# A change to a kernel

A Trainium2 kernel in raw Bass for eight cores. Each change is traced through the code before it is run; then its result is given, and at the end why.

## The inputs

From the reference program:

~~~python
kernel_name = 'mk_recurrent_d1_jaxref_1024_0d6967'
def setup_inputs(seed: int = 0):
    np.random.seed(seed)
    _w = jnp.asarray
    def _L0_attn_setup():
        import jax, jax.numpy as jnp
        import numpy as np
        import math
        D_MODEL = 1024
        N_HEADS = 16
        D_HEAD = D_MODEL // N_HEADS
        DECAY_MAX = 0.99
        LN_EPS = 1e-05
        def _decay_mask(S):
            i = jnp.arange(S, dtype=jnp.float32)[:, None]
            j = jnp.arange(S, dtype=jnp.float32)[None, :]
            diff = i - j
            return jnp.where(diff >= 0, jnp.power(jnp.float32(DECAY_MAX), diff), 0.0)
        key = jax.random.key(seed)
        ks = jax.random.split(key, 12)
        B, S = (2, 2048)
        x = jax.random.normal(ks[0], (B, S, D_MODEL), dtype=jnp.float32)
        def w(k):
            return jax.random.normal(k, (D_MODEL, D_MODEL), dtype=jnp.float32) * 0.02
        return {'x': x, 'Wq': w(ks[1]), 'bq': jnp.zeros((D_MODEL,), jnp.float32), 'Wk': w(ks[2]), 'bk': jnp.zeros((D_MODEL,), jnp.float32), 'Wv': w(ks[3]), 'bv': jnp.zeros((D_MODEL,), jnp.float32), 'Wg': w(ks[4]), 'bg': jnp.zeros((D_MODEL,), jnp.float32), 'Wo': w(ks[5]), 'bo': jnp.zeros((D_MODEL,), jnp.float32), 'gamma': jnp.ones((D_MODEL,), jnp.float32), 'beta': jnp.zeros((D_MODEL,), jnp.float32)}
    _L0_attn_in = _L0_attn_setup()
    def _L0_ffn_setup():
        import jax, jax.numpy as jnp
        import numpy as np
        N_EMBD = 1024
        N_STATE = 4096
        key = jax.random.key(seed)
        k_x, k_w1, k_b1, k_w2, k_b2 = jax.random.split(key, 5)
        x = jax.random.normal(k_x, (4, 2048, N_EMBD), dtype=jnp.float32)
        w1 = jax.random.normal(k_w1, (N_EMBD, N_STATE), dtype=jnp.float32) * (1.0 / np.sqrt(N_EMBD))
        b1 = jax.random.normal(k_b1, (N_STATE,), dtype=jnp.float32) * 0.02
        w2 = jax.random.normal(k_w2, (N_STATE, N_EMBD), dtype=jnp.float32) * (1.0 / np.sqrt(N_STATE))
        b2 = jax.random.normal(k_b2, (N_EMBD,), dtype=jnp.float32) * 0.02
        return {'x': x, 'w1': w1, 'b1': b1, 'w2': w2, 'b2': b2}
    _L0_ffn_in = _L0_ffn_setup()
    _d = {
        "L0_attn_x": _L0_attn_in["x"],
        "L0_attn_Wq": _L0_attn_in["Wq"],
        "L0_attn_bq": _L0_attn_in["bq"],
        "L0_attn_Wk": _L0_attn_in["Wk"],
        "L0_attn_bk": _L0_attn_in["bk"],
        "L0_attn_Wv": _L0_attn_in["Wv"],
        "L0_attn_bv": _L0_attn_in["bv"],
        "L0_attn_Wg": _L0_attn_in["Wg"],
        "L0_attn_bg": _L0_attn_in["bg"],
        "L0_attn_Wo": _L0_attn_in["Wo"],
        "L0_attn_bo": _L0_attn_in["bo"],
        "L0_attn_gamma": _L0_attn_in["gamma"],
        "L0_attn_beta": _L0_attn_in["beta"],
        "L0_ffn_w1": _L0_ffn_in["w1"],
        "L0_ffn_b1": _L0_ffn_in["b1"],
        "L0_ffn_w2": _L0_ffn_in["w2"],
        "L0_ffn_b2": _L0_ffn_in["b2"],
    }
    _x0 = _d["L0_attn_x"]
    _d["L0_attn_x"] = jax.random.normal(jax.random.fold_in(jax.random.key(seed), 1), (2, 8192, 1024), dtype=_x0.dtype)
    del _x0
    return _d
~~~

## The kernel

This version passes the check below. Parts that the changes do not touch are left out, as marked.

~~~python
import numpy as np
import ml_dtypes
from contextlib import ExitStack
import concourse.bass as bass
import concourse.mybir as mybir
from concourse.bass_utils import run_bass_kernel_spmd
F32 = mybir.dt.float32
BF16 = mybir.dt.bfloat16
I32 = mybir.dt.int32
AF = mybir.ActivationFunctionType
ALU = mybir.AluOpType
D = 0.99
SEG = 2048
PRE = 3072
CH = 128
NC = SEG // CH
NPT = PRE // 128
NPP = NPT // 2
DM = 1024
NDM = DM // 128
# ... lines 21 to 23 left out
NDH = DFF // 128
EPS = 1e-5
# ... lines 26 to 32 stand in the diff
    xseg = nc.dram_tensor("xseg", [128, NC * DM], F32, kind="ExternalInput")
    xpre = nc.dram_tensor("xpre", [128, NPT * DM], F32, kind="ExternalInput")
# ... lines 35 to 37 left out
    Wv = nc.dram_tensor("Wv", [128, NDM * DM], F32, kind="ExternalInput")
    Wg = nc.dram_tensor("Wg", [128, NDM * DM], F32, kind="ExternalInput")
    Wo = nc.dram_tensor("Wo", [128, NDM * DM], F32, kind="ExternalInput")
    w1 = nc.dram_tensor("w1", [128, NDH * DM], F32, kind="ExternalInput")
    w2 = nc.dram_tensor("w2", [128, NDH * DM], F32, kind="ExternalInput")
    bkv = nc.dram_tensor("bkv", [128, 2 * DM], F32, kind="ExternalInput")
    bgb = nc.dram_tensor("bgb", [128, 3 * DM], F32, kind="ExternalInput")
    bob = nc.dram_tensor("bob", [128, DM], F32, kind="ExternalInput")
    b2b = nc.dram_tensor("b2b", [128, DM], F32, kind="ExternalInput")
    out = nc.dram_tensor("out", [SEG, DM], F32, kind="ExternalOutput")
    s_scr = nc.dram_tensor("s_scr", [SEG, DM], F32, kind="Internal")
    w1b = nc.dram_tensor("w1b", [128, 24 * DM], BF16, kind="Internal")
    w2b = nc.dram_tensor("w2b", [128, NDH * DM], BF16, kind="Internal")
    st = ExitStack()
    def SB(name, shape, dtype):
        return st.enter_context(nc.sbuf_tensor(name, shape, dtype))
    def PS(name, n):
        return st.enter_context(nc.psum_tensor(name, [128, n], F32))
    def SEM(name):
        return st.enter_context(nc.semaphore(name))
    W3 = SB("W3", [128, 24576], BF16)
    WGO = SB("WGO", [128, 16384], BF16)
    W1A = SB("W1A", [128, 8192], BF16)
    xnT = SB("xnT", [128, 16384], BF16)
    AB = SB("AB", [128, 16384], BF16)
    HB = SB("HB", [128, 16384], BF16)
    EB = SB("EB", [128, 5120], F32)
# ... lines 65 to 77 stand in the diff
    def Wk_(dm, c0, n): return W3[:, 8192 + 1024 * dm + c0:8192 + 1024 * dm + c0 + n]
    def Wq_(dm, c0, n): return W3[:, 16384 + 1024 * dm + c0:16384 + 1024 * dm + c0 + n]
    def Wg_(dm, c0, n): return WGO[:, 1024 * dm + c0:1024 * dm + c0 + n]
    def Wo_(dm, c0, n): return WGO[:, 8192 + 1024 * dm + c0:8192 + 1024 * dm + c0 + n]
    def XH(j, c0, n):
        if j < 8:
            return W3[:, 16384 + 1024 * j + c0:16384 + 1024 * j + c0 + n]
# ... lines 85 to 94 left out
    def xnT_(dm, t0, n):
        return xnT[:, 2048 * dm + t0:2048 * dm + t0 + n]
    xnT3 = xnT[:, :].rearrange("p (d n) -> p d n", n=2048)
    MS3 = W1A[:, :].rearrange("p (b n) -> p b n", n=1024)
    Qb = [AB[:, 0:1024], AB[:, 1024:2048]]
    Kt = [AB[:, 2048:3072], AB[:, 3072:4096]]
    Kpad = AB[:, 4096:6144]
    Kp4 = Kpad.rearrange("p (h two n) -> p h two n", two=2, n=128)
# ... lines 103 to 109 stand in the diff
    bvB = HB[:, 9216:10240]
    bgS = HB[:, 10240:12288].bitcast(F32)
    gmS = HB[:, 12288:14336].bitcast(F32)
    btS = HB[:, 14336:16384].bitcast(F32)
    tS = EB[:, 0:1024]
    sstg = EB[:, 1024:2048]
    As = EB[:, 2048:2560].bitcast(BF16)
# ... lines 117 to 121 left out
    boS = EB[:, 4096:5120]
    xpb = [HB[:, 4096:8192].bitcast(F32), AB[:, 0:4096].bitcast(F32),
# ... lines 124 to 133 left out
    ring = [PS("ring%d" % k, 512) for k in range(4)]
    psc = PS("psc", 1024)
    pR = PS("pR", 1024)
# ... lines 137 to 151 stand in the diff
    l_w1r, l_w2g, l_w2o, l_w2h = SEM("w1r_in"), SEM("w2g_in"), SEM("w2o_in"), SEM("w2h_in")
    l_ss = SEM("s_stored")
# ... lines 154 to 161 left out
    p_k, p_v, p_q, p_g = SEM("k_summed"), SEM("v_summed"), SEM("q_summed"), SEM("g_summed")
    p_o = SEM("o_summed")
    p_sc, p_pv = SEM("scores_summed"), SEM("retained_summed")
    p_su = SEM("su_summed")
# ... lines 166 to 171 stand in the diff
    d_pe = SEM("dve_prefix_evicted")
    d_zs, d_tp = SEM("z_ready"), SEM("tp_evicted")
    d_bk = SEM("bkd_ready")
    d_k, d_v, d_g = SEM("k_ready"), SEM("v_ready"), SEM("g_evicted")
    d_m = SEM("masked")
    d_su = SEM("state_ready")
    d_t, d_as = SEM("centred"), SEM("as_ready")
    d_z, d_u, d_w, d_o = SEM("z_evicted"), SEM("u_step"), SEM("w_step"), SEM("out_ready")
    a_xh = SEM("prefix_tiles")
    a_pe = SEM("act_prefix_evicted")
    a_xn, a_xt, a_at = SEM("xn_ready"), SEM("xnT_ready"), SEM("asT_ready")
    a_q, a_kt, a_sb, a_sig, a_o = (SEM("q_ready"), SEM("kpad_ready"), SEM("sbd_ready"),
                                   SEM("sigmoid_ready"), SEM("o_evicted"))
    a_h, a_th = SEM("gelu_ready"), SEM("tanh_ready")
    g_ms, g_mb = SEM("zeroed"), SEM("mb_ready")
    g_gg, g_gb, g_s = SEM("gg_ready"), SEM("gb_ready"), SEM("s_ready")
    def sp_prog(e):
# ... lines 189 to 216 stand in the diff
                e.wait_ge(g_s, o + 1)
                e.dma_start(out=s_scr[128 * o:128 * o + 128, :], in_=sstg).then_inc(l_ss, 16)
        e.wait_ge(d_as, NC)
        e.wait_ge(p_pv, 4 * NC)
        e.dma_start(out=AB[:, :], in_=w2b[:, 16384:32768]).then_inc(l_w2h, 16)
        e.wait_ge(p_o, 2 * NC)
        e.dma_start(out=WGO[:, 8192:16384], in_=w2b[:, 8192:16384]).then_inc(l_w2o, 16)
# ... lines 224 to 241 left out
        e.wait_ge(l_out[0], 16 * NC)
# ... lines 243 to 252 stand in the diff
        e.memset(Kp4[0:64, :, 1, :], 0.0).then_inc(g_ms, 1)
# ... lines 254 to 258 left out
                      mcol[:, :].unsqueeze(2).broadcast_to([128, NDM, 128])).then_inc(g_mb, 1)
# ... lines 260 to 289 stand in the diff
            nch[0] += 1
            ins.then_inc(d_ch, 1)
        def after_step():
            v.wait_ge(d_ch, nch[0])
        def bn(src, k):
            step(v.bn_stats(bnst[:, 12 * k:12 * k + 6], src[:, 0:512]))
            step(v.bn_stats(bnst[:, 12 * k + 6:12 * k + 12], src[:, 512:1024]))
            after_step()
            step(v.bn_aggr(mv[:, 2 * k:2 * k + 2], bnst[:, 12 * k:12 * k + 12]))
        def var_of(k, n):
            return mv[:, 2 * k:2 * (k + n)].rearrange("p (t two) -> p t two", two=2)[:, :, 1:2]
        def mean_of(k, n):
            return mv[:, 2 * k:2 * (k + n)].rearrange("p (t two) -> p t two", two=2)[:, :, 0:1]
        def rsqrt(cs):
# ... lines 304 to 307 left out
            step(v.tensor_scalar(nY.bitcast(I32)[:, cs], nY.bitcast(I32)[:, cs], MAGIC + 1,
                                 None, ALU.add))
            for _ in range(2):
                after_step()
                step(v.tensor_tensor(nT[:, cs], nY[:, cs], nY[:, cs], ALU.mult))
                after_step()
                step(v.scalar_tensor_tensor(nT[:, cs], nT[:, cs], -0.5, vE[:, cs],
                                            ALU.mult, ALU.mult))
                after_step()
# ... lines 317 to 342 stand in the diff
        v.tensor_copy(MS(1, 128, 448), bank[2][:, 0:448]).then_inc(d_pe, 1)
# ... lines 344 to 361 stand in the diff
        v.tensor_copy(MS3[:, 2:8, 128:256],
# ... lines 363 to 371 left out
        v.tensor_scalar(bkd, bkd, cS[:, C_KD:C_KD + 1], None, ALU.mult).then_inc(d_bk, 1)
        for ns in range(2):
            v.wait_ge(p_z, ns + 1)
            v.scalar_tensor_tensor(zS[:, 512 * ns:512 * ns + 512], bvB[:, 512 * ns:512 * ns + 512],
                                   cS[:, C_SUM:C_SUM + 1], bank[ns], ALU.mult, ALU.add
                                   ).then_inc(d_zs, 1)
        for n in range(NDM):
            at = 7 - n
            v.wait_ge(p_tp, n + 1)
            v.scalar_tensor_tensor(TP[at], bvB, mcol[:, at:at + 1], [psc, pR][n % 2][:, :],
                                   ALU.mult, ALU.add).then_inc(d_tp, 1)
        v.wait_ge(d_zs, 2)
# ... lines 384 to 389 left out
        def K(c):
            for ns in range(2):
                v.wait_ge(p_k, 2 * c + ns + 1)
                if c == 0:
                    v.wait_ge(d_bk, 1)
                if c >= 2:
                    v.wait_ge(p_su, 2 * (c - 1))
                v.scalar_tensor_tensor(Kt[c % 2][:, 512 * ns:512 * ns + 512],
                                       ring[slot(c, U_K0 + ns)][:, :], cS[:, C_KD:C_KD + 1],
                                       bkd[:, 512 * ns:512 * ns + 512], ALU.mult, ALU.add
                                       ).then_inc(d_k, 1)
        def V(c, ns):
            v.wait_ge(p_v, 2 * c + ns + 1)
            if c >= 2:
# ... lines 404 to 419 stand in the diff
                v.wait_ge(p_pv, 4 * a + b - 1)
            v.tensor_tensor(Pb[b % 2].rearrange("p (h n) -> p h n", n=128),
                            psc[:, 512 * (b % 2):512 * (b % 2) + 512].rearrange(
                                "p (h n) -> p h n", n=128),
# ... lines 424 to 436 stand in the diff
                v.wait_ge(p_su, 2 * a + 2)
                v.wait_ge(a_sb, 2 * a + 2)
                v.scalar_tensor_tensor(S3[r0:r0 + 64], S3[r0:r0 + 64], D128,
                                       psc3[r0:r0 + 64, :, r0:r0 + 64], ALU.mult, ALU.add
# ... lines 441 to 453 stand in the diff
        after_step()
        for hh in range(2):
            r0 = 64 * hh
            v.tensor_tensor(S3[r0:r0 + 64], S3[r0:r0 + 64], psc3[r0:r0 + 64, :, r0:r0 + 64],
# ... lines 458 to 491 stand in the diff
            z, th = zF[q % 2], thF[q % 2]
# ... lines 493 to 495 left out
            v.tensor_tensor(z, bank[4 + q % 4], b2S[:, c0:c0 + 512], ALU.add).then_inc(d_z, 1)
            v.wait_ge(a_th, q + 1)
            v.scalar_tensor_tensor(th, th, 1.0, z, ALU.add, ALU.mult).then_inc(d_u, 1)
            v.wait_ge(d_u, q + 1)
            v.wait_ge(l_s[q % 2], 16 * (q // 2 + 1))
            v.scalar_tensor_tensor(th, th, 0.5, sF[q % 2], ALU.mult, ALU.mult).then_inc(d_w, 1)
            v.wait_ge(d_w, q + 1)
            v.wait_ge(l_x[q % 2], 16 * (q // 2 + 1))
# ... lines 504 to 510 stand in the diff
                         scale=scA[:, NPT + c:NPT + c + 1]).then_inc(a_xn, 1)
        def xT(c):
            a.wait_ge(p_xt, c + 1)
            a.copy(xnT3[:, :, 128 * c:128 * c + 128],
                   ringb[slot(c - 1, U_XT)].rearrange("p (d n) -> p d n", n=128)
                   ).then_inc(a_xt, 1)
        def Q(c, half):
            a.wait_ge(p_q, 2 * c + half + 1)
            if c >= 2:
                a.wait_ge(p_pv, 4 * (c - 1))
            for f in range(4 * half, 4 * half + 4):
                k = a.activation(Qb[c % 2][:, 128 * f:128 * f + 128],
                                 ring[slot(c, U_Q0 + half)][:, 128 * (f % 4):128 * (f % 4) + 128],
                                 AF.Identity, bias=cS[:, C_BQ + f:C_BQ + f + 1])
            k.then_inc(a_q, 1)
        def KT(c):
            a.wait_ge(p_kt, c + 1)
            if c == 0:
                a.wait_ge(g_ms, 3)
            else:
                a.wait_ge(p_sc, 4 * c)
            src = ringb[slot(c, U_KT)].rearrange("p (h n) -> p h n", n=128)
            a.copy(Kp4[0:64, :, 0, :], src[0:64]).then_inc(a_kt, 1)
            a.copy(Kp4[64:128, :, 1, :], src[64:128]).then_inc(a_kt, 1)
# ... lines 535 to 543 left out
                             scale=D128).then_inc(a_sb, 1)
# ... lines 545 to 551 stand in the diff
            if o >= 1:
                a.wait_ge(p_o, 2 * o)
            a.copy(AsT, ringb[k]).then_inc(a_at, 1)
        def O(o, ns, k):
            a.wait_ge(p_o, 2 * o + ns + 1)
            if o >= 1 and ns == 0:
                a.wait_ge(l_ss, 16 * o)
            a.copy(sstg[:, 512 * ns:512 * ns + 512], ring[k][:, :]).then_inc(a_o, 1)
        def gelu(g, lt):
# ... lines 561 to 564 left out
            if k == 8:
                a.wait_ge(d_g, 2 * NC)
                a.wait_ge(g_gb, NC)
            a.activation(HB[:, 512 * lt:512 * lt + 512], ring[hslot(k)][:, :], AF.Gelu,
                         bias=cS[:, C_B1 + lt:C_B1 + lt + 1]).then_inc(a_h, 1)
        j = 0
        for nb in [2, 4, 4, 4, 4, 4, 2]:
            a.wait_ge(d_xs, j + nb)
            for k in range(nb):
                jt = j + k
                pr = jt // 2
                a.activation(XH(jt, 0, 1024),
                             xpb[pr % 5][:, 1024 * (jt % 2):1024 * (jt % 2) + 1024],
                             AF.Identity, bias=biA[:, jt:jt + 1], scale=scA[:, jt:jt + 1]
                             ).then_inc(a_xh, 1)
# ... lines 580 to 608 left out
               ).then_inc(a_pe, 1)
# ... lines 610 to 653 stand in the diff
            if g >= 1:
# ... lines 655 to 661 left out
    def pe_prog(t):
        def mm(o, l, r, start, stop):
            return t.matmul(o, l, r, start=start, stop=stop, skip_group_check=True)
        t.wait_ge(d_cb, 1)
        for j in range(NPT):
            t.wait_ge(a_xh, j + 1)
# ... lines 668 to 707 left out
        t.wait_ge(l_wv, 16)
        t.wait_ge(d_pe, 5)
        t.wait_ge(a_pe, 6)
        for ns in range(2):
# ... lines 712 to 722 left out
        def xT(c):
            t.wait_ge(a_xn, c + 1)
# ... lines 725 to 731 stand in the diff
                                ident)
            i.then_inc(p_xt, 1)
        for n in range(NDM):
# ... lines 735 to 746 left out
            if n == 4:
                xT(0)
        def K(c):
            t.wait_ge(a_xt, c + 1)
# ... lines 751 to 767 stand in the diff
            i.then_inc(p_v, 1)
# ... lines 769 to 794 stand in the diff
            t.wait_ge(d_k, 2 * c + 2)
            t.wait_ge(a_q, 2 * c + 1)
            k = ringb[slot(c, U_KT)]
            for hp in range(NP):
                i = t.transpose(k[:, 128 * hp:128 * hp + 128],
                                Kt[c % 2][:, 128 * hp:128 * hp + 128], ident)
            i.then_inc(p_kt, 1)
        def scores(a, b):
            if b == 0:
                t.wait_ge(a_q, 2 * a + 2)
                t.wait_ge(a_kt, 2 * a + 2)
                t.wait_ge(d_su, 2 * a + 2)
            elif b >= 2:
                t.wait_ge(d_m, 4 * a + b - 1)
            for h in range(4 * b, 4 * b + 4):
                c0 = 512 * (b % 2) + 128 * (h % 4)
                i = mm(psc[:, c0:c0 + 128], Kpad[:, 128 * h:128 * h + 128],
                       Qb[a % 2][:, 128 * (h // 2):128 * (h // 2) + 128], True, True)
            i.then_inc(p_sc, 1)
        def retained(a, b):
            if b == 0:
                t.wait_ge(a_sb, 2 * a + 2)
                t.wait_ge(d_v, 2 * a + 2)
                if a >= 1:
                    t.wait_ge(d_t, a)
# ... lines 820 to 827 left out
        def su(a):
            t.wait_ge(d_m, 4 * a + 4)
            for hp in range(NP):
                i = mm(psc[:, 128 * hp:128 * hp + 128], Kt[a % 2][:, 128 * hp:128 * hp + 128],
                       Vb[a % 2][:, 128 * hp:128 * hp + 128], True, True)
                if hp % 4 == 3:
                    i.then_inc(p_su, 1)
        def asT(o, k):
            t.wait_ge(d_as, o + 1)
            for dm in range(NDM):
                i = t.transpose(ringb[k][:, 128 * dm:128 * dm + 128],
                                As[:, 128 * dm:128 * dm + 128], ident)
            i.then_inc(p_at, 1)
        def O(o, ns, k):
            t.wait_ge(a_at, o + 1)
            if o == 0:
                t.wait_ge(l_wo, 16)
            for dm in range(NDM):
# ... lines 846 to 851 stand in the diff
            for at in range(NDM):
                i = mm(psc[:, 128 * hp:128 * hp + 128], Wk_(at, 128 * hp, 128),
                       TP[at][:, 128 * hp:128 * hp + 128], at == 0, at == NDM - 1)
        i.then_inc(p_s0, 1)
        V(0, 0)
# ... lines 857 to 896 stand in the diff
                       dm == 0, dm == NDM - 1)
# ... lines 898 to 946 stand in the diff
            H(0, lt)
        for g in range(NGF):
            if g >= 1:
                for lt in range(NDH):
                    t.wait_ge(a_h, 32 * g + lt - 3)
                    H(g, lt)
            else:
# ... lines 954 to 956 left out
                t.wait_ge(d_t, NC)
            for q in range(8 * g, 8 * g + 8):
# ... lines 959 to 961 left out
                for lt in range(NDH):
                    if q % 8 == 0:
                        t.wait_ge(a_h, 32 * g + lt + 1)
# ... lines 965 to 985 left out
def shared_inputs(inputs):
# ... lines 987 to 990 left out
    w1 = np.asarray(inputs["L0_ffn_w1"], f32).reshape(NDM, 128, NDH, 128)
    return dict(
        Wq=_pm(inputs["L0_attn_Wq"], NDM, DM),
        Wk=_pm(inputs["L0_attn_Wk"], NDM, DM),
        Wv=_pm(inputs["L0_attn_Wv"], NDM, DM),
        Wg=_pm(inputs["L0_attn_Wg"], NDM, DM),
        Wo=_pm(inputs["L0_attn_Wo"], NDM, DM),
        w1=np.ascontiguousarray(w1.transpose(1, 2, 0, 3).reshape(128, NDH * DM)),
        w2=_pm(inputs["L0_ffn_w2"], NDH, DM),
        bkv=rows(inputs["L0_attn_bk"], inputs["L0_attn_bv"]),
        bgb=rows(inputs["L0_attn_bg"], inputs["L0_attn_gamma"], inputs["L0_attn_beta"]),
        bob=rows(inputs["L0_attn_bo"]), b2b=rows(inputs["L0_ffn_b2"]),
    )
def core_inputs(inputs, core, shared=None):
# ... lines 1005 to 1008 left out
    xseg = np.ascontiguousarray(x[b, t0:t0 + SEG], f32)
    xpre = np.zeros((PRE, DM), f32)
    lo = max(0, t0 - PRE)
    if t0 > 0:
        xpre[PRE - (t0 - lo):] = x[b, lo:t0]
    pos = np.arange(PRE, dtype=np.float64)
    c = D ** (PRE - pos)
    c[pos < PRE - t0] = 0.0
    kd, eps, tri, ident = _host_consts()
# ... lines 1018 to 1024 stand in the diff
    m.update(xseg=_pm(xseg, NC, DM), xpre=_pm(xpre, NPT, DM),
             cst=np.ascontiguousarray(cst, dtype=f32))
    return m
def kernel(**inputs):
# ... lines 1029 to 1033 left out
    full = np.concatenate(shards, axis=0).reshape(2, 8192, 1024)
# ... lines 1035 to 1051 left out
~~~

## The check

Each version is built for the chip and then run in the instruction-level simulator with its race detector on. The run must end, and the outputs must be finite and agree with the reference within bounds. A version can fail by a data race, a semaphore race, a deadlock, NaN or inf, wrong values, a read of memory that it has not written, or a refusal by the build. The simulator fills memory that was never written with NaN and refuses most reads of bytes that still belong to an earlier tile. The race detector takes semaphore waits and drains, with what follows from them, as order. Queue order serves between TensorE's matmuls and transposes, except in the row-tile case below; on another engine it does not order a compute instruction's write after an earlier compute instruction's read, whatever the distance. It also counts as data races, when nothing orders them, two engines on one PSUM bank and 32-partition quadrant, reads included; two matmuls from different row tiles of one tiling mode into one bank and quadrant; and two Pool instructions in which different Q7 cores both read or both write the same 16 partitions, the cores being counted from each operand's start partition. A wait on an engine's compute instruction covers its earlier compute instructions. Most reads of SBUF or PSUM bytes last written under another tensor's name are refused, padding included.

## Change 1, to the kernel above

~~~diff
--- before.py
+++ after.py
@@ -26,7 +26,7 @@
 MAGIC = 0x5f3759df
 D128 = float(D ** 128)
 NGF = 4
-C_SQ, C_SUM, C_KD, C_EPS, C_BQ, C_BK, C_B1, C_TRI, C_ID = 0, 24, 25, 26, 27, 35, 43, 75, 203
+C_SQ, C_SUM, C_KD, C_EPS, C_BQ, C_BK, C_B1, C_TRI, C_ID = 0, 26, 27, 28, 29, 37, 45, 77, 205
 NCC = C_ID + 64
 def build_nc():
     nc = bass.Bass("TRN2", target_bir_lowering=False, dynamic_dma_scratch_size=8192)
@@ -65,13 +65,13 @@
     cS = SB("cS", [128, NCC], F32)
     cB = SB("cB", [128, NPT], BF16)
     mcol = SB("mcol", [128, NDM], F32)
-    bnst = SB("bnst", [128, 84], F32)
-    mv = SB("mv", [128, 14], F32)
+    bnst = SB("bnst", [128, 120], F32)
+    mv = SB("mv", [128, 20], F32)
     scA = SB("scA", [128, NPT + NC], F32)
     biA = SB("biA", [128, NPT + NC], F32)
-    vE = SB("vE", [128, 8], F32)
-    nY = SB("nY", [128, 8], F32)
-    nT = SB("nT", [128, 8], F32)
+    vE = SB("vE", [128, 10], F32)
+    nY = SB("nY", [128, 10], F32)
+    nT = SB("nT", [128, 10], F32)
     ident = cS[:, C_ID:C_ID + 64].bitcast(BF16)
     tri4 = cS[:, C_TRI:C_TRI + 128].unsqueeze(1).broadcast_to([128, 4, 128])
     def Wv_(dm, c0, n): return W3[:, 1024 * dm + c0:1024 * dm + c0 + n]
@@ -103,7 +103,7 @@
     Vb = [AB[:, 6144:7168], AB[:, 7168:8192]]
     Pb = [AB[:, 8192:8704], AB[:, 8704:9216]]
     xnb = AB[:, 9216:10240]
-    Gb = [AB[:, 10240:12288].bitcast(F32), AB[:, 12288:14336].bitcast(F32)]
+    Gb = AB[:, 10240:12288].bitcast(F32)
     GG = AB[:, 14336:16384].bitcast(F32)
     xg = [HB[:, 4096:6144].bitcast(F32), HB[:, 6144:8192].bitcast(F32)]
     bkd = HB[:, 8192:9216]
@@ -137,15 +137,17 @@
     ringb = [k[:, :].bitcast(BF16) for k in ring]
     bank = [ring[0][:, :], ring[1][:, :], ring[2][:, :], ring[3][:, :],
             psc[:, 0:512], psc[:, 512:1024], pR[:, 0:512], pR[:, 512:1024]]
-    (U_K0, U_K1, U_AT, U_V0, U_V1, U_Q0, U_Q1, U_O0, U_O1, U_KT, U_XT, U_G0, U_G1) = range(13)
+    (U_K0, U_K1, U_G0, U_G1, U_V0, U_V1, U_Q0, U_AT, U_Q1, U_XT, U_KT, U_O0, U_O1) = range(13)
     def slot(i, u):
         return (13 * i + u) % 4
     def hslot(k):
-        return (13 * NC + (k + 1 if k < 4 else k + 3 if k < 7 else k + 4 if k < 8 else k + 6)) % 4
+        return (13 * NC + (k + 2 if k < 2 else k + 3 if k < 3 else k + 5 if k < 6
+                           else k + 6 if k < 7 else k + 8)) % 4
     l_cst, l_bkv, l_bg, l_bo = SEM("consts_in"), SEM("bkv_in"), SEM("bgb_in"), SEM("bo_in")
     l_b2 = SEM("b2_in")
     l_xp = [SEM("xpre%d_in" % k) for k in range(5)]
-    l_xs = SEM("xseg_in")
+    l_x0 = SEM("xpre_first_in")
+    l_xs = [SEM("xseg0_in"), SEM("xseg1_in")]
     l_wv, l_wk, l_wq, l_wg, l_wo = (SEM("wv_in"), SEM("wk_in"), SEM("wq_in"), SEM("wg_in"),
                                     SEM("wo_in"))
     l_w1a, l_w1c, l_w2c = SEM("w1a_in"), SEM("w1_cast"), SEM("w2_cast")
@@ -166,6 +168,7 @@
     p_kt, p_xt, p_at = SEM("k_transposed"), SEM("xn_transposed"), SEM("as_transposed")
     p_h, p_y = SEM("h_summed"), SEM("y_summed")
     d_ch = SEM("dve_chain")
+    d_nw = SEM("newton_step")
     d_xs = SEM("prefix_stats")
     d_ln = SEM("xseg_stats")
     d_cb = SEM("cb_ready")
@@ -189,28 +192,31 @@
         def xpre_pair(pr):
             e.dma_start(out=xpb[pr % 5], in_=xpre[:, 2048 * pr:2048 * pr + 2048]
                         ).then_inc(l_xp[pr % 5], 16)
-        xpre_pair(0)
+        e.dma_start(out=xpb[0][:, 0:1024], in_=xpre[:, 0:1024]).then_inc(l_x0, 16)
         e.dma_start(out=cS[:, :], in_=cst[:, :]).then_inc(l_cst, 16)
+        e.dma_start(out=xpb[0][:, 1024:2048], in_=xpre[:, 1024:2048]).then_inc(l_xp[0], 16)
         for pr in range(1, NPP):
             if pr >= 5:
                 e.wait_ge(a_xh, 2 * (pr - 5) + 2)
             xpre_pair(pr)
+        def x_chunk(c):
+            e.dma_start(out=xg[c % 2], in_=xseg[:, 1024 * c:1024 * c + 1024]
+                        ).then_inc(l_xs[c % 2], 16)
         e.wait_ge(a_xh, 2 * 10 + 2)
-        e.dma_start(out=HB[:, 4096:8192].bitcast(F32), in_=xseg[:, 0:2048]).then_inc(l_xs, 16)
-        e.dma_start(out=HB[:, 10240:16384].bitcast(F32), in_=bgb[:, :]).then_inc(l_bg, 16)
-        e.dma_start(out=boS, in_=bob[:, :]).then_inc(l_bo, 16)
+        x_chunk(0)
+        x_chunk(1)
+        e.wait_ge(a_xn, 1)
+        x_chunk(2)
         for i in range(NC + 2):
-            if i % 2 == 0 and i // 2 + 1 < NC // 2:
-                pr = i // 2 + 1
-                e.wait_ge(a_xn, 2 * pr)
-                e.dma_start(out=HB[:, 4096:8192].bitcast(F32),
-                            in_=xseg[:, 2048 * pr:2048 * pr + 2048]).then_inc(l_xs, 16)
+            if i + 3 < NC:
+                e.wait_ge(a_xn, i + 2)
+                x_chunk(i + 3)
             if i == NC:
                 e.wait_ge(p_q, 2 * NC)
-                e.wait_ge(l_w1c, 16)
+                e.wait_ge(l_w1c, 16 * 6)
                 e.dma_start(out=W3[:, :], in_=w1b[:, :]).then_inc(l_w1r, 16)
                 e.wait_ge(p_g, 2 * NC)
-                e.wait_ge(l_w2c, 16)
+                e.wait_ge(l_w2c, 16 * 8)
                 e.dma_start(out=WGO[:, 0:8192], in_=w2b[:, 0:8192]).then_inc(l_w2g, 16)
             if i >= 2:
                 o = i - 2
@@ -243,10 +249,9 @@
         e.wait_ge(l_out[1], 16 * NC)
     def pool_prog(e):
         e.memset(Sbd, 0.0).then_inc(g_ms, 1)
+        e.wait_ge(l_xp[0], 16 * 3)
+        e.dma_start(out=W3[:, 0:8192], in_=Wv[:, :]).then_inc(l_wv, 16)
         e.dma_start(out=HB[:, 8192:10240], in_=bkv[:, :]).then_inc(l_bkv, 16)
-        e.wait_ge(a_xh, 8)
-        e.dma_start(out=W3[:, 0:8192], in_=Wv[:, :]).then_inc(l_wv, 16)
-        e.wait_ge(a_xh, 18)
         e.dma_start(out=W3[:, 8192:16384], in_=Wk[:, :]).then_inc(l_wk, 16)
         e.wait_ge(a_xh, NPT)
         e.wait_ge(g_ms, 1)
@@ -260,30 +265,41 @@
         e.wait_ge(p_m, 9)
         e.dma_start(out=W3[:, 16384:24576], in_=Wq[:, :]).then_inc(l_wq, 16)
         e.dma_start(out=WGO[:, 0:8192], in_=Wg[:, :]).then_inc(l_wg, 16)
+        e.dma_start(out=HB[:, 10240:16384].bitcast(F32), in_=bgb[:, :]).then_inc(l_bg, 16)
         e.dma_start(out=WGO[:, 8192:16384], in_=Wo[:, :]).then_inc(l_wo, 16)
+        e.dma_start(out=boS, in_=bob[:, :]).then_inc(l_bo, 16)
         e.wait_ge(p_tp, 8)
         e.dma_start(out=W1A[:, :], in_=w1[:, 0:8192]).then_inc(l_w1a, 16)
-        e.dma_start(out=w1b[:, :], in_=w1[:, 8192:32768]).then_inc(l_w1c, 16)
-        e.dma_start(out=w2b[:, :], in_=w2[:, :]).then_inc(l_w2c, 16)
         e.wait_ge(l_bg, 16)
-        e.wait_ge(l_bo, 16)
         e.wait_ge(g_mb, 1)
-        for i in range(NC + 2):
-            if i >= 2:
-                o = i - 2
+        for i in range(1, NC + 2):
+            a, o = i - 1, i - 2
+            if a < NC:
+                e.wait_ge(a_sig, 2 * a + 2)
+                if a >= 1:
+                    e.wait_ge(d_t, a)
+                    e.wait_ge(g_gb, a)
+                if o >= 1:
+                    e.wait_ge(g_s, o)
+                e.tensor_tensor(GG, Gb, gmS, ALU.mult).then_inc(g_gg, 1)
+                e.wait_ge(g_gg, a + 1)
+                e.tensor_tensor(Gb, Gb, btS, ALU.mult).then_inc(g_gb, 1)
+            if 1 <= i <= 6:
+                k = i - 1
+                e.dma_start(out=w1b[:, 4096 * k:4096 * k + 4096],
+                            in_=w1[:, 8192 + 4096 * k:12288 + 4096 * k]).then_inc(l_w1c, 16)
+            elif i <= 14:
+                k = i - 7
+                e.dma_start(out=w2b[:, 4096 * k:4096 * k + 4096],
+                            in_=w2[:, 4096 * k:4096 * k + 4096]).then_inc(l_w2c, 16)
+            if o >= 0:
                 e.wait_ge(a_o, 2 * o + 2)
-                e.wait_ge(g_gb, min(i, NC))
+                e.wait_ge(g_gb, min(a + 1, NC))
+                if o == 0:
+                    e.wait_ge(l_bo, 16)
                 e.tensor_tensor(sstg, sstg, boS, ALU.add).then_inc(g_s, 1)
-            if i < NC:
-                e.wait_ge(a_sig, 2 * i + 2)
-                if i >= 1:
-                    e.wait_ge(d_t, i)
-                    e.wait_ge(g_gb, i)
-                if i >= 2:
-                    e.wait_ge(g_s, i - 1)
-                e.tensor_tensor(GG, Gb[i % 2], gmS, ALU.mult).then_inc(g_gg, 1)
-                e.wait_ge(g_gg, i + 1)
-                e.tensor_tensor(Gb[i % 2], Gb[i % 2], btS, ALU.mult).then_inc(g_gb, 1)
+    BN = [1, 1, 2, 4, 4, 4, 4, 2, 2]
+    B0 = [sum(BN[:b]) for b in range(len(BN))]
     def dve_prog(v):
         nch = [0]
         def step(ins):
@@ -317,26 +333,67 @@
                 step(v.scalar_tensor_tensor(nY[:, cs], nT[:, cs], 1.5, nY[:, cs],
                                             ALU.add, ALU.mult))
             after_step()
-        def x_scale(k, n):
-            after_step()
-            step(v.tensor_scalar(vE[:, k:k + n], var_of(k, n), EPS, None, ALU.add))
-            rsqrt(slice(k, k + n))
+        def scale_step(b, n):
+            j, nb = B0[b], BN[b]
+            k = 4 * (b % 2)
+            cs, ct = slice(k, k + nb), slice(j, j + nb)
+            if n == 0:
+                after_step()
+                i = v.tensor_scalar(vE[:, cs], var_of(k, nb), EPS, None, ALU.add)
+            else:
+                v.wait_ge(d_nw, 10 * b + n)
+            if n == 1:
+                i = v.tensor_scalar(nY.bitcast(I32)[:, cs], vE.bitcast(I32)[:, cs], 1, -1,
+                                    ALU.logical_shift_right, ALU.bitwise_xor)
+            if n == 2:
+                i = v.tensor_scalar(nY.bitcast(I32)[:, cs], nY.bitcast(I32)[:, cs], MAGIC + 1,
+                                    None, ALU.add)
+            if n in (3, 6):
+                i = v.tensor_tensor(nT[:, cs], nY[:, cs], nY[:, cs], ALU.mult)
+            if n in (4, 7):
+                i = v.scalar_tensor_tensor(nT[:, cs], nT[:, cs], -0.5, vE[:, cs],
+                                           ALU.mult, ALU.mult)
+            if n in (5, 8):
+                i = v.scalar_tensor_tensor(nY[:, cs], nT[:, cs], 1.5, nY[:, cs],
+                                           ALU.add, ALU.mult)
+            if n == 9:
+                i = v.tensor_tensor(scA[:, ct], nY[:, cs], cS[:, C_SQ + j:C_SQ + j + nb], ALU.mult)
+            if n < 10:
+                i.then_inc(d_nw, 1)
+            else:
+                v.scalar_tensor_tensor(biA[:, ct], mean_of(k, nb), -1.0, scA[:, ct],
+                                       ALU.mult, ALU.mult).then_inc(d_xs, nb)
         v.wait_ge(l_cst, 16)
         v.tensor_copy(cB[:, :], cS[:, C_SQ:C_SQ + NPT]).then_inc(d_cb, 1)
-        j = 0
-        for nb in [2, 4, 4, 4, 4, 4, 2]:
-            for k in range(nb):
-                pr = (j + k) // 2
-                if (j + k) % 2 == 0:
+        for b in range(len(BN)):
+            n = 0 if b >= 4 else 11
+            for k in range(BN[b]):
+                jt, kk = B0[b] + k, 4 * (b % 2) + k
+                pr = jt // 2
+                if jt == 0:
+                    v.wait_ge(l_x0, 16)
+                elif jt == 1 or jt % 2 == 0:
                     v.wait_ge(l_xp[pr % 5], 16 * (pr // 5 + 1))
-                bn(xpb[pr % 5][:, 1024 * ((j + k) % 2):1024 * ((j + k) % 2) + 1024], k)
-            x_scale(0, nb)
-            step(v.tensor_tensor(scA[:, j:j + nb], nY[:, 0:nb], cS[:, C_SQ + j:C_SQ + j + nb],
-                                 ALU.mult))
-            after_step()
-            v.scalar_tensor_tensor(biA[:, j:j + nb], mean_of(0, nb), -1.0,
-                                   scA[:, j:j + nb], ALU.mult, ALU.mult).then_inc(d_xs, nb)
-            j += nb
+                src = xpb[pr % 5][:, 1024 * (jt % 2):1024 * (jt % 2) + 1024]
+                step(v.bn_stats(bnst[:, 12 * kk:12 * kk + 6], src[:, 0:512]))
+                if n < 11:
+                    scale_step(b - 1, n)
+                    n += 1
+                step(v.bn_stats(bnst[:, 12 * kk + 6:12 * kk + 12], src[:, 512:1024]))
+                if n < 11:
+                    scale_step(b - 1, n)
+                    n += 1
+                after_step()
+                step(v.bn_aggr(mv[:, 2 * kk:2 * kk + 2], bnst[:, 12 * kk:12 * kk + 12]))
+                if n < 11:
+                    scale_step(b - 1, n)
+                    n += 1
+            while n < 11:
+                scale_step(b - 1, n)
+                n += 1
+            if b < 3 or b == len(BN) - 1:
+                for n in range(11):
+                    scale_step(b, n)
         v.wait_ge(p_m, 1)
         v.tensor_copy(MS(0, 0, 512), bank[0]).then_inc(d_pe, 1)
         v.wait_ge(p_m, 2)
@@ -344,18 +401,16 @@
         v.wait_ge(p_m, 5)
         v.tensor_copy(mcol[:, :], bank[7][:, 0:NDM]).then_inc(d_pe, 1)
         v.tensor_copy(MS(2, 256, 384), bank[4][:, 0:384]).then_inc(d_pe, 1)
-        def x_pair(pr, k, t):
-            if t == 0:
-                v.wait_ge(l_xs, 16 * (pr + 1))
-            bn(xg[t], k + t)
-            if t == 1:
-                x_scale(k, 2)
-                cs = slice(NPT + 2 * pr, NPT + 2 * pr + 2)
-                step(v.tensor_copy(scA[:, cs], nY[:, k:k + 2]))
-                v.scalar_tensor_tensor(biA[:, cs], mean_of(k, 2), -1.0, nY[:, k:k + 2],
-                                       ALU.mult, ALU.mult).then_inc(d_ln, 1)
-        x_pair(0, 4, 0)
-        x_pair(0, 4, 1)
+        v.wait_ge(l_xs[0], 16)
+        bn(xg[0], 8)
+        v.wait_ge(l_xs[1], 16)
+        bn(xg[1], 9)
+        after_step()
+        step(v.tensor_scalar(vE[:, 8:10], var_of(8, 2), EPS, None, ALU.add))
+        rsqrt(slice(8, 10))
+        step(v.tensor_copy(scA[:, NPT:NPT + 2], nY[:, 8:10]))
+        v.scalar_tensor_tensor(biA[:, NPT:NPT + 2], mean_of(8, 2), -1.0, nY[:, 8:10],
+                               ALU.mult, ALU.mult).then_inc(d_ln, 2)
         v.wait_ge(p_m, 6)
         v.tensor_copy(MS(3, 384, 320), bank[0][:, 0:320]).then_inc(d_pe, 1)
         v.wait_ge(p_tr, 2)
@@ -404,16 +459,14 @@
                 v.wait_ge(p_su, 2 * (c - 1))
             v.tensor_tensor(Vb[c % 2][:, 512 * ns:512 * ns + 512], ring[slot(c, U_V0 + ns)][:, :],
                             bvB[:, 512 * ns:512 * ns + 512], ALU.add).then_inc(d_v, 1)
-        def G(c):
-            if c >= 2:
-                v.wait_ge(d_as, c - 1)
-            for ns in range(2):
-                v.wait_ge(p_g, 2 * c + ns + 1)
-                if c == 0:
-                    v.wait_ge(l_bg, 16)
-                v.tensor_tensor(Gb[c % 2][:, 512 * ns:512 * ns + 512],
-                                ring[slot(c, U_G0 + ns)][:, :],
-                                bgS[:, 512 * ns:512 * ns + 512], ALU.add).then_inc(d_g, 1)
+        def G(c, ns):
+            if ns == 0 and c >= 1:
+                v.wait_ge(d_as, c)
+            v.wait_ge(p_g, 2 * c + ns + 1)
+            if c == 0:
+                v.wait_ge(l_bg, 16)
+            v.tensor_tensor(Gb[:, 512 * ns:512 * ns + 512], ring[slot(c + 1, U_G0 + ns)][:, :],
+                            bgS[:, 512 * ns:512 * ns + 512], ALU.add).then_inc(d_g, 1)
         def mask(a, b):
             v.wait_ge(p_sc, 4 * a + b + 1)
             if 4 * a + b >= 2:
@@ -424,13 +477,23 @@
                             tri4, ALU.mult).then_inc(d_m, 1)
         def r_stats(a, ns):
             v.wait_ge(p_pv, 4 * a + 2 * ns + 2)
-            step(v.bn_stats(bnst[:, 72 + 6 * ns:78 + 6 * ns], pR[:, 512 * ns:512 * ns + 512]))
-        def r_scale():
+            step(v.bn_stats(bnst[:, 108 + 6 * ns:114 + 6 * ns], pR[:, 512 * ns:512 * ns + 512]))
+        def x_stats(c):
+            v.wait_ge(l_xs[c % 2], 16 * (c // 2 + 1))
+            bn(xg[c % 2], 8)
             after_step()
-            step(v.bn_aggr(mv[:, 12:14], bnst[:, 72:84]))
+            step(v.tensor_scalar(vE[:, 8:9], mv[:, 17:18], EPS, None, ALU.add))
+        def x_scale(c):
+            cs = slice(NPT + c, NPT + c + 1)
+            step(v.tensor_copy(scA[:, cs], nY[:, 8:9]))
+            v.scalar_tensor_tensor(biA[:, cs], mv[:, 16:17], -1.0, nY[:, 8:9],
+                                   ALU.mult, ALU.mult).then_inc(d_ln, 1)
+        def r_scale(k):
             after_step()
-            step(v.tensor_tensor(vE[:, 6:7], mv[:, 13:14], cS[:, C_EPS:C_EPS + 1], ALU.add))
-            rsqrt(slice(6, 7))
+            step(v.bn_aggr(mv[:, 18:20], bnst[:, 108:120]))
+            after_step()
+            step(v.tensor_tensor(vE[:, 9:10], mv[:, 19:20], cS[:, C_EPS:C_EPS + 1], ALU.add))
+            rsqrt(slice(k, 10))
         def state(a):
             for hh in range(2):
                 r0 = 64 * hh
@@ -441,13 +504,13 @@
                                        ).then_inc(d_su, 1)
         def late(a):
             v.wait_ge(g_gg, a + 1)
-            v.scalar_tensor_tensor(tS, pR[:, :], mv[:, 12:13], GG, ALU.subtract, ALU.mult
+            v.scalar_tensor_tensor(tS, pR[:, :], mv[:, 18:19], GG, ALU.subtract, ALU.mult
                                    ).then_inc(d_t, 1)
             v.wait_ge(d_t, a + 1)
             v.wait_ge(g_gb, a + 1)
             if a >= 1:
                 v.wait_ge(p_at, a)
-            v.scalar_tensor_tensor(As, tS, nY[:, 6:7], Gb[a % 2], ALU.mult, ALU.add
+            v.scalar_tensor_tensor(As, tS, nY[:, 9:10], Gb, ALU.mult, ALU.add
                                    ).then_inc(d_as, 1)
         K(0)
         v.wait_ge(p_s0, 1)
@@ -458,34 +521,35 @@
                             ALU.add).then_inc(d_su, 1)
         V(0, 0)
         V(0, 1)
-        G(0)
-        for i in range(1, NC):
+        x_stats(2)
+        rsqrt(slice(8, 9))
+        x_scale(2)
+        for i in range(1, NC + 1):
             a = i - 1
-            K(i)
+            if i < NC:
+                K(i)
             mask(a, 0)
-            V(i, 0)
+            G(a, 0)
             mask(a, 1)
-            V(i, 1)
+            G(a, 1)
+            if i < NC:
+                V(i, 0)
             mask(a, 2)
-            ln = i % 2 == 1 and i < NC - 1
-            if ln:
-                x_pair((i + 1) // 2, 4, 0)
+            if i < NC:
+                V(i, 1)
             mask(a, 3)
             r_stats(a, 0)
-            if ln:
-                x_pair((i + 1) // 2, 4, 1)
+            if i + 2 < NC:
+                x_stats(i + 2)
             r_stats(a, 1)
-            r_scale()
-            state(a)
+            if i + 2 < NC:
+                r_scale(8)
+                x_scale(i + 2)
+            else:
+                r_scale(9)
+            if i < NC:
+                state(a)
             late(a)
-            G(i)
-        a = NC - 1
-        for b in range(4):
-            mask(a, b)
-        r_stats(a, 0)
-        r_stats(a, 1)
-        r_scale()
-        late(a)
         v.wait_ge(l_b2, 16)
         for q in range(2 * NC):
             c0 = 512 * (q % 2)
@@ -504,7 +568,7 @@
             v.tensor_tensor(z, th, xF[q % 2], ALU.add).then_inc(d_o, 1)
     def act_prog(a):
         def xnorm(c):
-            a.wait_ge(d_ln, c // 2 + 1)
+            a.wait_ge(d_ln, c + 1)
             if c >= 1:
                 a.wait_ge(p_xt, c)
             a.activation(xnb, xg[c % 2], AF.Identity, bias=biA[:, NPT + c:NPT + c + 1],
@@ -545,7 +609,7 @@
         def sig(c):
             for ns in range(2):
                 a.wait_ge(d_g, 2 * c + ns + 1)
-                g = Gb[c % 2][:, 512 * ns:512 * ns + 512]
+                g = Gb[:, 512 * ns:512 * ns + 512]
                 a.activation(g, g, AF.Sigmoid).then_inc(a_sig, 1)
         def asT(o, k):
             a.wait_ge(p_at, o + 1)
@@ -610,44 +674,43 @@
         a.copy(MS(7, 768, 128), bank[7].bitcast(BF16)[:, 256:384]).then_inc(a_pe, 1)
         xnorm(0)
         xT(0)
+        xnorm(1)
         Q(0, 0)
         Q(0, 1)
-        xnorm(1)
+        xT(1)
         KT(0)
-        xT(1)
         sbd(0)
-        sig(0)
         for i in range(1, NC):
             o = i - 2
+            if i + 1 < NC:
+                xnorm(i + 1)
+            sig(i - 1)
+            Q(i, 0)
             if o >= 0:
                 asT(o, slot(i, U_AT))
-            Q(i, 0)
             Q(i, 1)
+            if i + 1 < NC:
+                xT(i + 1)
+            KT(i)
             if o >= 0:
                 O(o, 0, slot(i, U_O0))
-            if i + 1 < NC:
-                xnorm(i + 1)
-            if o >= 0:
                 O(o, 1, slot(i, U_O1))
-            KT(i)
-            if i + 1 < NC:
-                xT(i + 1)
             sbd(i)
-            sig(i)
-        asT(NC - 2, slot(NC, 0))
+        sig(NC - 1)
         gelu(0, 0)
         gelu(0, 1)
+        asT(NC - 2, slot(NC, 4))
         gelu(0, 2)
+        O(NC - 2, 0, slot(NC, 6))
+        O(NC - 2, 1, slot(NC, 7))
         gelu(0, 3)
-        O(NC - 2, 0, slot(NC, 5))
-        O(NC - 2, 1, slot(NC, 6))
         gelu(0, 4)
         gelu(0, 5)
+        asT(NC - 1, slot(NC, 11))
         gelu(0, 6)
-        asT(NC - 1, slot(NC, 10))
+        O(NC - 1, 0, slot(NC, 13))
+        O(NC - 1, 1, slot(NC, 14))
         gelu(0, 7)
-        O(NC - 1, 0, slot(NC, 12))
-        O(NC - 1, 1, slot(NC, 13))
         for lt in range(8, NDH):
             gelu(0, lt)
         for g in range(NGF):
@@ -725,7 +788,7 @@
             if c == 0:
                 t.wait_ge(d_zs, 2)
             else:
-                t.wait_ge(a_q, 2 * c)
+                t.wait_ge(d_v, 2 * c)
             k = ringb[slot(c - 1, U_XT)]
             for dm in range(NDM):
                 i = t.transpose(k[:, 128 * dm:128 * dm + 128], xnb[:, 128 * dm:128 * dm + 128],
@@ -751,17 +814,14 @@
             for ns in range(2):
                 if c == 0:
                     t.wait_ge(l_wk, 16)
-                elif ns == 0:
+                elif ns == 1:
                     t.wait_ge(a_kt, 2 * c)
                 for dm in range(NDM):
                     i = mm(ring[slot(c, U_K0 + ns)][:, :], xnT_(dm, 128 * c, 128),
                            Wk_(dm, 512 * ns, 512), dm == 0, dm == NDM - 1)
                 i.then_inc(p_k, 1)
         def V(c, ns):
-            if ns == 1:
-                t.wait_ge(d_k, 2 * c + 1)
-            elif c >= 1:
-                t.wait_ge(d_g, 2 * c)
+            t.wait_ge(d_k, 2 * c + ns + 1)
             for dm in range(NDM):
                 i = mm(ring[slot(c, U_V0 + ns)][:, :], xnT_(dm, 128 * c, 128),
                        Wv_(dm, 512 * ns, 512), dm == 0, dm == NDM - 1)
@@ -769,26 +829,19 @@
         def Q(c, half):
             if c == 0:
                 t.wait_ge(l_wq, 16)
-            if half == 0:
-                t.wait_ge(d_k, 2 * c + 2)
-            elif c >= 2:
-                t.wait_ge(a_at, c - 1)
-            else:
-                t.wait_ge(d_g, 2 * c)
+            if half == 1:
+                t.wait_ge(d_v, 2 * c + 1)
+            elif c >= 1:
+                t.wait_ge(d_g, 2 * c - 1)
             for f in range(4 * half, 4 * half + 4):
                 for dm in range(NDM):
-                    i = mm(ring[slot(c, U_Q0 + half)][:, 128 * (f % 4):128 * (f % 4) + 128],
+                    i = mm(ring[slot(c, U_Q0 if half == 0 else U_Q1)]
+                           [:, 128 * (f % 4):128 * (f % 4) + 128],
                            Wq_(dm, 128 * f, 128), xnT_(dm, 128 * c, 128), dm == 0, dm == NDM - 1)
             i.then_inc(p_q, 1)
         def G(c, ns):
-            if c == 0:
-                t.wait_ge(l_wg, 16)
-            if c >= 2:
-                t.wait_ge(a_o, 2 * (c - 2) + ns + 1)
-            else:
-                t.wait_ge(d_v, 2 * c + ns + 1)
             for dm in range(NDM):
-                i = mm(ring[slot(c, U_G0 + ns)][:, :], xnT_(dm, 128 * c, 128),
+                i = mm(ring[slot(c + 1, U_G0 + ns)][:, :], xnT_(dm, 128 * c, 128),
                        Wg_(dm, 512 * ns, 512), dm == 0, dm == NDM - 1)
             i.then_inc(p_g, 1)
         def KT(c):
@@ -846,6 +899,7 @@
                 i = mm(ring[k][:, :], AsT[:, 128 * dm:128 * dm + 128], Wo_(dm, 512 * ns, 512),
                        dm == 0, dm == NDM - 1)
             i.then_inc(p_o, 1)
+        t.wait_ge(d_zs, 2)
         K(0)
         t.wait_ge(d_tp, 8)
         for hp in range(NP):
@@ -857,40 +911,45 @@
         V(0, 1)
         Q(0, 0)
         Q(0, 1)
+        xT(1)
         KT(0)
-        xT(1)
-        G(0, 0)
-        G(0, 1)
+        t.wait_ge(l_wg, 16)
         for i in range(1, NC):
             a, o = i - 1, i - 2
             K(i)
             scores(a, 0)
-            if o >= 0:
-                t.wait_ge(d_g, 2 * i - 1)
-                asT(o, slot(i, U_AT))
+            if i >= 3:
+                t.wait_ge(a_o, 2 * (i - 3) + 1)
+            elif i == 2:
+                t.wait_ge(d_g, 2)
+            G(a, 0)
+            scores(a, 1)
+            if i >= 3:
+                t.wait_ge(a_o, 2 * (i - 3) + 2)
+            else:
+                t.wait_ge(a_q, 2 * i)
+            G(a, 1)
             V(i, 0)
-            scores(a, 1)
-            V(i, 1)
             retained(a, 0)
             scores(a, 2)
-            Q(i, 0)
+            V(i, 1)
             retained(a, 1)
             scores(a, 3)
-            Q(i, 1)
+            Q(i, 0)
             retained(a, 2)
             if o >= 0:
-                t.wait_ge(d_v, 2 * i + 1)
-                O(o, 0, slot(i, U_O0))
+                t.wait_ge(d_g, 2 * i)
+                asT(o, slot(i, U_AT))
+            Q(i, 1)
             retained(a, 3)
-            if o >= 0:
-                t.wait_ge(d_v, 2 * i + 2)
-                O(o, 1, slot(i, U_O1))
-            su(a)
-            KT(i)
             if i + 1 < NC:
                 xT(i + 1)
-            G(i, 0)
-            G(i, 1)
+            KT(i)
+            su(a)
+            if o >= 0:
+                O(o, 0, slot(i, U_O0))
+                t.wait_ge(a_q, 2 * i + 2)
+                O(o, 1, slot(i, U_O1))
         def H(g, lt):
             for dm in range(NDM):
                 i = mm(ring[hslot(32 * g + lt)][:, :], w1_(lt, dm), xnT_(dm, 512 * g, 512),
@@ -898,49 +957,53 @@
             i.then_inc(p_h, 1)
         a = NC - 1
         scores(a, 0)
+        t.wait_ge(d_v, 2 * NC)
+        G(a, 0)
+        scores(a, 1)
         t.wait_ge(a_kt, 2 * NC)
-        asT(NC - 2, slot(NC, 0))
-        t.wait_ge(l_w1a, 16)
-        t.wait_ge(a_q, 2 * NC)
-        H(0, 0)
-        scores(a, 1)
-        t.wait_ge(d_g, 2 * NC)
-        H(0, 1)
+        G(a, 1)
         retained(a, 0)
         scores(a, 2)
-        H(0, 2)
+        t.wait_ge(l_w1a, 16)
+        t.wait_ge(a_o, 2 * NC - 5)
+        H(0, 0)
         retained(a, 1)
         scores(a, 3)
+        t.wait_ge(a_o, 2 * NC - 4)
+        H(0, 1)
+        retained(a, 2)
+        t.wait_ge(d_g, 2 * NC)
+        asT(NC - 2, slot(NC, 4))
+        H(0, 2)
+        retained(a, 3)
+        t.wait_ge(a_h, 1)
+        O(NC - 2, 0, slot(NC, 6))
+        t.wait_ge(a_h, 2)
+        O(NC - 2, 1, slot(NC, 7))
         t.wait_ge(a_at, NC - 1)
         H(0, 3)
-        retained(a, 2)
-        t.wait_ge(a_h, 1)
-        O(NC - 2, 0, slot(NC, 5))
-        retained(a, 3)
-        t.wait_ge(a_h, 2)
-        O(NC - 2, 1, slot(NC, 6))
         t.wait_ge(a_h, 3)
         H(0, 4)
+        t.wait_ge(a_o, 2 * NC - 3)
+        H(0, 5)
+        t.wait_ge(a_o, 2 * NC - 2)
+        asT(NC - 1, slot(NC, 11))
         t.wait_ge(a_h, 4)
-        H(0, 5)
-        t.wait_ge(a_o, 2 * NC - 3)
         H(0, 6)
-        t.wait_ge(a_o, 2 * NC - 2)
-        asT(NC - 1, slot(NC, 10))
         t.wait_ge(a_h, 5)
+        O(NC - 1, 0, slot(NC, 13))
+        t.wait_ge(a_h, 6)
+        O(NC - 1, 1, slot(NC, 14))
+        t.wait_ge(a_at, NC)
         H(0, 7)
-        t.wait_ge(a_h, 6)
-        O(NC - 1, 0, slot(NC, 12))
+        t.wait_ge(l_w1r, 16)
         t.wait_ge(a_h, 7)
-        O(NC - 1, 1, slot(NC, 13))
-        t.wait_ge(l_w1r, 16)
-        t.wait_ge(a_at, NC)
         H(0, 8)
+        t.wait_ge(a_o, 2 * NC - 1)
+        H(0, 9)
+        t.wait_ge(a_o, 2 * NC)
+        H(0, 10)
         t.wait_ge(a_h, 8)
-        H(0, 9)
-        t.wait_ge(a_o, 2 * NC - 1)
-        H(0, 10)
-        t.wait_ge(a_o, 2 * NC)
         H(0, 11)
         for lt in range(12, NDH):
             t.wait_ge(a_h, lt - 3)
@@ -1018,7 +1081,8 @@
     def colT(v, nt):
         return np.asarray(v, f32).reshape(nt, 128).T
     cst = np.concatenate([
-        np.sqrt(c).reshape(NPT, 128).T.astype(f32), np.full((128, 1), c.sum(), f32),
+        np.sqrt(c).reshape(NPT, 128).T.astype(f32), np.ones((128, 2), f32),
+        np.full((128, 1), c.sum(), f32),
         kd.astype(f32), eps.astype(f32), colT(inputs["L0_attn_bq"], NDM),
         colT(inputs["L0_attn_bk"], NDM), colT(inputs["L0_ffn_b1"], NDH), tri, ident], axis=1)
     m = dict(shared if shared is not None else shared_inputs(inputs))
~~~

### Trace

1. Hunks in order.
- Constants: `C_SUM` and later columns move by 2; `bnst`, `mv`, `vE`, `nY`, `nT` grow.
- `Gb` becomes one buffer.
- Ring units are renumbered, `hslot` is rewritten, `l_xs` splits in two, `l_x0` and `d_nw` are new.
- SP: first prefix pair in two halves, xseg loaded by chunk, cast waits 96 and 128.
- Pool: `bgb` and `bob` loads move here, casts are cut in 6 and 8, G work runs for `a = i - 1`.
- DVE: `scale_step` pipelines the prefix statistics; `G(c, ns)` lags one trip; `x_stats`/`x_scale` per chunk.
- ACT: `xnorm` waits, `sig`, loop order, tail order.
- PE: ring waits, loop order, tail.
- Host: two columns of ones in `cst`.

2. Constants. 24 square roots plus 2 ones give 26, so SUM 26, KD 27, EPS 28, BQ 29, BK 37, B1 45, TRI 77, ID 205. These match the concatenation. The widest batch slice is `C_SQ + 22 : C_SQ + 24`. Closed.

3. Prefix batches. `BN` sums to 1, 2, 4, 8, 12, 16, 20, 22, 24; ACT waits for `d_xs` at 2, 6, 10, 14, 18, 22, 24. Can deferral starve the loads? Batch 3 (tiles 4 to 7) finishes its scale while tiles 8 to 11 are read. Pair 5 needs `a_xh` 2, given by `d_xs` 2. Then `d_xs` 8 gives `a_xh` 6, enough for pairs 6 and 7 (4 and 6). `d_xs` 12 gives `a_xh` 10 for pairs 8 and 9; `d_xs` 16 gives 14 for pairs 10 and 11. No cycle.

4. The chain inside. Step n waits `d_nw` at 10*b + n, and each batch adds 10. Step 0 follows `after_step()`. Could the other half of `mv` be overwritten while step 10 reads it? Batches alternate k = 0 and 4. The next `bn_aggr` on that half waits for a `bn_stats` issued after step 10, which covers it. `bnst` reaches 96 for kk = 7, then 96:108 for x (108:120 for `bn(xg[1], 9)`) and 108:120 for r, within 120. Closed.

5. Loads. `l_xp[0]` gets pairs 0 (second half), 5, 10, so Pool's wait of 48 is reachable. `x_chunk(i + 3)` goes to buffer (i+1)%2 after `a_xn` i + 2, so `xnorm(i + 1)` has read it. The DVE statistics of that chunk precede through `d_ln`. The Wv and Wk loads lose `a_xh` waits; the aliases of `xpb` and `XH` are partly left out, so this is not judged.

6. Single `Gb`. DVE `G(c, 0)` waits `d_as` c, after `late(c - 1)` read it, and `late` waited for Pool's `g_gb` c. `sig` follows `d_g`; Pool follows `a_sig`; GG is rewritten after `d_t` a. In-place `btS` follows `g_gg` a + 1. Ordered.

7. Ring in the steady loop, each unit reusing the bank of the unit four before. K0 after XT: `a_xt`. K1 after KT: `a_kt` 2c. G0 and G1 after O0 and O1: `a_o` 2(i-3)+1 and +2. V0 and V1 after K0 and K1: `d_k`. Q0 after G0: `d_g` 2i - 1. AT after G1: `d_g` 2i. Q1 after V0, XT after V1: `d_v`. KT after Q0: `a_q` 2i + 1. O0 after AT: `a_at`; O1 after Q1: `a_q` 2i + 2.
First trips: at i = 1, G1 is 16, bank 0, last Q1(0) at 8, closed by `a_q` 2. At i = 2, G0 is 28, bank 0, last G1(0) at 16, closed by `d_g` 2; G1 is 29, last Q1(1) at 21, closed by `a_q` 4. At i = 7 the general row holds.

8. Queue orders at a middle trip. PE goes K, scores 0, G0, scores 1, G1, V0, retained 0, scores 2, V1; DVE goes K, mask 0, G0, mask 1, G1, V0, mask 2, V1, mask 3. These agree. ACT's Q0, asT, Q1, xT, KT, O agree with PE's order. `xnorm(i + 1)` needs `d_ln` i + 2, from `x_scale(i + 1)` in DVE trip i - 1. No cycle found.

9. Tail, a = 15. At i = 15 the units start at 195: Q0 201 (bank 1), Q1 203 (3), KT 205 (1), O0 206 (2), O1 207 (3). V1 is 200 (0). The tail's `G(a, ns)` writes `ring[slot(c + 1, U_G0 + ns)]`: slot(16, 2) = 210, bank 2, and 211, bank 3. Who held bank 2? `O(13, 0)`, read by ACT's `a.copy(sstg..., ring[k])`, which signals `a_o` 27.
The wait before `G(a, 0)` is `t.wait_ge(d_v, 2 * NC)`, which frees bank 0 (V1). Before `G(a, 1)` it is `a_kt` 32, which frees bank 1. Neither frees bank 2 or 3.

10. Does something else order ACT's `O(13, 0)` before `G(15, 0)`? `scores(15, 0)` waits `a_q` 32, `a_kt` 32 and `d_su` 32. ACT trip 15 is `KT(i)`, then `O(o, 0...)`, `O(o, 1...)`, `sbd(i)`; `a_kt` precedes the O copies. `d_su` 32 is `state(14)`, which waits `a_sb` 30 from ACT trip 14, before `O(13)`. `d_v` 32 comes earlier still on DVE. `a_sb` 32 would cover it, but is waited in `retained(15, 0)`, after both G matmul groups. So the PE write to bank 2 and the ACT read of it are unordered, and likewise bank 3.

11. The next user. `hslot(0)` = (208 + 2) % 4 = 2, `hslot(1)` = 3: the very banks of G(15). `H(0, 0)` waits `l_w1a` and `a_o` 2*16 - 5 = 27, not `d_g` 31. Before it, `scores(a, 2)` waits `d_m` 61, which is `mask(15, 0)`; DVE reads G(15, 0) after that mask. The `d_m` 62 wait, `scores(a, 3)`, comes after `H(0, 0)`. So `H(0, 0)` can also overwrite bank 2 under DVE's `v.tensor_tensor(Gb..., ring[slot(c + 1, U_G0 + ns)]...)`. The wait `d_g` 32 comes only at `asT(NC - 2, slot(NC, 4))`, bank 0.
The tail waits fit G in slots 0 and 1 of row 16, while both PE and DVE address 2 and 3.

12. Remaining tail. AT slot 4, H2 5, O 6 and 7, H3 8, H4 9, H5 10, AT 11, H6 12, O 13 and 14, H7 15 form one run that follows slots 0 to 3, in line with the finding. Casts: 6 and 8 DMAs match 96 and 128.

13. Ranking. The first fault met is G(15, 0) against ACT's `O(13, 0)` copy on bank 2, unordered by any wait; the second is `H(0, 0)` against DVE's read of G(15, 0). The Trainium skill's PSUM page says two engines on one bank and quadrant must be kept apart by semaphores. Values could go wrong too, but the detector is expected to report the unordered accesses first. No deadlock was found before that point. The forecast is a data race on the ring in the tail.

Verdict before the run: it fails with a data race (chance of passing: 4 in 100).

### Result

The version read memory that it had not written, or went out of bounds.

~~~text
RuntimeError: Attempt to read data for psum tensor ring3 (id: 4) accessed memory that's partially uninitialized
~~~

## Trying a fix

The message names ring3 and a read of partly unwritten data. The renumbering gives `U_Q0` 6, `U_AT` 7, `U_Q1` 8. PE's `Q` was adapted, but ACT's `Q` still reads `ring[slot(c, U_Q0 + half)]`. For `Q(0, 1)` that is slot(0, 7) = ring 3, while PE wrote slot(0, 8) = ring 0; no ring unit had used ring 3 yet, and the prefix likely wrote only part of it. ACT has to read unit 8, through `U_Q0 + 2 * half`. The trace missed this. The bank fault of steps 9 to 11 is separate: `G(NC - 1, ns)` must take slots 0 and 1 of row NC, banks 0 and 1, which the tail waits free. PE and DVE therefore share a `gslot`.

~~~diff
--- before.py
+++ after.py
@@ -141,4 +141,6 @@
     def slot(i, u):
         return (13 * i + u) % 4
+    def gslot(c, ns):
+        return slot(c + 1, U_G0 + ns if c + 1 < NC else ns)
     def hslot(k):
         return (13 * NC + (k + 2 if k < 2 else k + 3 if k < 3 else k + 5 if k < 6
@@ -466,5 +468,5 @@
             if c == 0:
                 v.wait_ge(l_bg, 16)
-            v.tensor_tensor(Gb[:, 512 * ns:512 * ns + 512], ring[slot(c + 1, U_G0 + ns)][:, :],
+            v.tensor_tensor(Gb[:, 512 * ns:512 * ns + 512], ring[gslot(c, ns)][:, :],
                             bgS[:, 512 * ns:512 * ns + 512], ALU.add).then_inc(d_g, 1)
         def mask(a, b):
@@ -585,5 +587,5 @@
             for f in range(4 * half, 4 * half + 4):
                 k = a.activation(Qb[c % 2][:, 128 * f:128 * f + 128],
-                                 ring[slot(c, U_Q0 + half)][:, 128 * (f % 4):128 * (f % 4) + 128],
+                                 ring[slot(c, U_Q0 + 2 * half)][:, 128 * (f % 4):128 * (f % 4) + 128],
                                  AF.Identity, bias=cS[:, C_BQ + f:C_BQ + f + 1])
             k.then_inc(a_q, 1)
@@ -842,5 +844,5 @@
         def G(c, ns):
             for dm in range(NDM):
-                i = mm(ring[slot(c + 1, U_G0 + ns)][:, :], xnT_(dm, 128 * c, 128),
+                i = mm(ring[gslot(c, ns)][:, :], xnT_(dm, 128 * c, 128),
                        Wg_(dm, 512 * ns, 512), dm == 0, dm == NDM - 1)
             i.then_inc(p_g, 1)
~~~

ACT and PE now name the same bank for both halves of Q. In the tail, `d_v` 32 frees bank 0 and `a_kt` 32 frees bank 1 for the last G, `a_o` 27 and 28 free banks 2 and 3 for H, and `d_g` 32 precedes the next use of banks 0 and 1. No count or allocation changes. The remaining risk lies in the Wv and Wk loads that lost their `a_xh` waits and in left-out aliases. Chance of passing: 83 in 100.

The patched version passed the check.

The pass confirms both patched places together (the patched version was not run on a chip). The patch cures the mismatch and adds no wait, so no overlap and no part of the change is given up. The `gslot` edits were not tested alone: the first run stopped before the tail, so that race rests on the printed waits. What the prefix left in ring 3 was an inference from left-out lines, and the first try marked it as likely.

## Why change 1 failed

The deciding rule comes from the code: producer and consumer must name one slot. Before the change the two query units were 5 and 6, so `U_Q0 + half` was right.

The tail has its own rule, from the check: two engines on one PSUM bank and quadrant, reads included, need a wait between them. The waits before the last G belong to slots 0 and 1 of row `NC`, so a G in slots 2 and 3 had none. Before the change G of a chunk took slots of its own row.

A chip would be harmed: by the code ACT would evict other data into `Qb`, and the Trainium skill's PSUM page says that nothing resets PSUM data within a process, so leftovers would pass as queries (not run).

The trace in hindsight. Step 7 went wrong. It wrote "O1 after Q1: `a_q` 2i + 2" and used `a_q` as proof that ACT had emptied the bank of `U_Q1`, without computing the address of ACT's read. The same holds for its "closed by `a_q` 2" and "closed by `a_q` 4" in the first trips. Its "O0 after AT: `a_at`" also misses that ACT's `Q(i, 1)` reads the AT bank again after that copy. Step 8 then called the ACT and PE orders alike, comparing names only. Step 1 noted the renumbering, but no step computed the unit that ACT's unchanged `Q` reads.

The diff's PE side shows `U_Q0 if half == 0 else U_Q1`, a sign that the units were no longer adjacent and that the unchanged reader needed the same look.

Step 13's ranking is false: the read at c = 0 comes long before the tail, and the run reported an unwritten read, not the forecast data race. Step 2 also misnames a slice: `C_SQ + 22 : C_SQ + 24` is the last batch slice, not the widest, since `BN` has batches of four; all the slices still end within the 24 square roots.

Steps 9 to 11 hold by the printed waits.

To carry over. When a change renumbers ring units, recompute the bank for every unchanged reader that derives its unit by arithmetic, such as `U_Q0 + half`, and compare it with the bank the producer writes for the same unit in the same trip. A semaphore count does not show that the reader used that bank.
